# A change to a kernel

A Trainium2 kernel in raw Bass. Each change is traced through the code before it is run; then its result is given, and at the end why.

## The inputs

From the reference program:

~~~python
kernel_name = 'mk_hybrid_d1_jaxref_r4_e774d6'
~~~

The reference program's inputs, by name, type and shape:

~~~text
L0_attn_a_x: float32 [8, 2048, 256]
L0_attn_a_in_proj_w: float32 [512, 256]
L0_attn_a_sel_proj_w: float32 [2072, 256]
L0_attn_a_out_proj_w: float32 [256, 512]
L0_attn_a_A_log: float32 [8]
L0_attn_a_dt_bias: float32 [8]
L0_attn_a_rms_weight: float32 [512]
L0_attn_b_in_w: float32 [256, 768]
L0_attn_b_in_b: float32 [768]
L0_attn_b_short_w: float32 [768, 3]
L0_attn_b_short_b: float32 [768]
L0_attn_b_mlp_w1: float32 [3, 64]
L0_attn_b_mlp_b1: float32 [64]
L0_attn_b_mlp_w2: float32 [64, 64]
L0_attn_b_mlp_b2: float32 [64]
L0_attn_b_mlp_w3: float32 [64, 64]
L0_attn_b_mlp_b3: float32 [64]
L0_attn_b_mlp_wo: float32 [64, 256]
L0_attn_b_freq: float32 [1, 64]
L0_attn_b_filt_bias: float32 [256]
L0_attn_b_out_w: float32 [256, 256]
L0_attn_b_out_b: float32 [256]
L0_ffn_W_r: float32 [256, 256]
L0_ffn_W_k: float32 [256, 256]
L0_ffn_W_v: float32 [256, 256]
L0_ffn_mu_r: float32 [256]
L0_ffn_mu_k: float32 [256]
~~~

## The kernel

This version passes the check below. Parts that the changes do not touch are left out, as marked.

~~~python
import numpy as np
import concourse.bass as bass
from concourse import mybir
from collections import namedtuple
from contextlib import ExitStack
F32 = mybir.dt.float32
BF16 = mybir.dt.bfloat16
F32R = mybir.dt.float32r
ALU = mybir.AluOpType
ACT = mybir.ActivationFunctionType
BATCH, SEQ, DIM = 8, 2048, 256
HEADS, HEAD_U, STATE = 8, 64, 128
# ... lines 13 to 16 left out
KT = DIM // 128
GROUP = 4
# ... lines 19 to 21 left out
P_COS, P_SIN, P_A, P_G, P_RHO, P_W, P_EL, P_ET, P_ALL = 0, 8, 24, 40, 48, 56, 64, 72, 80
# ... lines 23 to 28 left out
def wait(eng, sem, value):
    if isinstance(value, int) and value <= 0:
        return
    eng.wait_ge(sem, value)
def over(ap, n):
    return ap.unsqueeze(len(ap.shape)).broadcast_to(list(ap.shape) + [n])
def normalise_tokens(nc, ctx, t):
    sb = lambda name, shape, dt=F32: ctx.enter_context(nc.sbuf_tensor(name, shape, dt))
# ... lines 37 to 42 left out
    xn, stats, mean_var = two("xn_g", [128, 4, DIM]), two("stats_g", [128, 4, 6]), two("mean_var_g", [128, 4, 2])
# ... lines 44 to 64 left out
    with nc.Block() as block:
# ... lines 66 to 106 left out
        def _(dve):
# ... lines 108 to 119 left out
            def normalise(n, g, v):
# ... lines 121 to 123 left out
                for q in range(4):
                    last = v_.tensor_scalar(xn[p][:, q, :], xg[v % R][:, q, :], mean_var[p][:, q, 0:1], rstd[p][:, q:q + 1],
# ... lines 126 to 136 left out
        def _(pe):
            pe.wait_ge(consts, 1)
            pe.wait_ge(w_in, 16)
            def transpose(n, g, v):
# ... lines 141 to 143 left out
                for k in range(KT):
                    for q in range(4):
                        last = nc.tensor.transpose(p_tr[p][k][:, q * TOK:(q + 1) * TOK],
                                                   xn[p][:, q, k * 128:(k + 1) * 128], t["ident"][:, :])
# ... lines 148 to 162 left out
        def _(act):
            def copy_and_store(n, g, v):
# ... lines 165 to 168 left out
                for k in range(KT):
                    last = nc.scalar.copy(xt[p][:, :, k, :], p_tr[p][k][:, :].rearrange("p (q t) -> p q t", q=4))
# ... lines 171 to 177 left out
def scan_parameters(nc, ctx, t):
    sb = lambda name, shape, dt=F32: ctx.enter_context(nc.sbuf_tensor(name, shape, dt))
# ... lines 180 to 186 left out
    pp = [ctx.enter_context(nc.psum_tensor(f"p_sp{k}", [128, COLS])) for k in range(4)]
# ... lines 188 to 192 left out
    with nc.Block() as block:
# ... lines 194 to 282 left out
        def _(act):
            s_ = nc.scalar
            act.wait_ge(dve_done, 1)
            s_.activation(arr["e1"][:, :], arr["m"][:, :], ACT.Exp, scale=-1.0)
            s_.activation(as3(arr["e2"][:, :]), t["scal"][:, :, 8:16], ACT.Exp, scale=-1.0)
            s_.activation(a_neg[:, :], a_neg[:, :], ACT.Exp)
            act.drain()
            s_.activation(arr["e1"][:, :], arr["e1"][:, :], ACT.Ln, bias=1.0)
            act.drain().then_inc(act_done, 1)
            act.wait_ge(dve_done, 4)
            s_.activation(arr["off"][:, :], arr["r"][:, :], ACT.Sin)
            s_.activation(arr["gam"][:, :], arr["m"][:, :], ACT.Sin)
            act.drain().then_inc(act_done, 1)
            act.wait_ge(pe_done, 2)
            s_.activation(col(P_EL), as3(pp[0][:, :]), ACT.Exp)
            s_.activation(col(P_W), as3(pp[1][:, :]), ACT.Exp)
            s_.activation(col(P_ET), as3(pp[3][:, :]), ACT.Exp)
            act.drain().then_inc(act_done, 1)
            act.wait_ge(pe_done, 3)
            s_.activation(el_rows[:, :, :], pp[2][:, :].rearrange("p (b n) -> p b n", b=BATCH), ACT.Exp)
# ... lines 303 to 318 left out
                nc.tensor.matmul(pp[1][:, c], t["after"][:, :], arr["a"][:, c], start=True, stop=True)
# ... lines 320 to 324 left out
def long_filter(nc, ctx, t):
    sb = lambda name, shape, dt=F32: ctx.enter_context(nc.sbuf_tensor(name, shape, dt))
# ... lines 327 to 403 left out
def mixer_and_first_ffn(nc, ctx, t):
    sb = lambda name, shape, dt=F32: ctx.enter_context(nc.sbuf_tensor(name, shape, dt))
    W4 = GROUP * STATE
    H64 = GROUP * HEAD_U
    QUAD = 4
    QUADS = TILES // QUAD
    SPAN = QUAD * TOK
    ident, ident_b, upto, after, mask = t["ident"], t["ident_b"], t["upto"], t["after"], t["mask"]
# ... lines 412 to 416 left out
    w_r, w_k, w_v, mu = t["w_r_sb"], t["w_k_sb"], t["w_v_sb"], t["mu_sb"]
    mu_rest = sb("mu_rest", [128, 2, KT])
# ... lines 419 to 422 left out
    with ExitStack() as early:
        stage = early.enter_context(nc.sbuf_tensor("stage", [128, KT, 2560 + INNER], F32))
        with nc.Block() as block:
            @block.sync
            def _(sp):
                by_k = lambda name: t[name].rearrange("(k p) n -> p k n", p=128)
                for dst, src in ((stage[:, :, 0:2048], by_k("w_bc")), (stage[:, :, 2048:2560], by_k("w_u")), (stage[:, :, 2560:], by_k("in_w")),
                                 (w_out[:, :, :], by_k("w_out")), (rms_w[:, :], t["rms_w"]), (in_b[:, :], t["in_b"]), (short[:, :, :], t["short"]),
                                 (mu[:, :, :], t["mu"]), (w_r[:, :, :], by_k("w_r")), (w_k[:, :, :], by_k("w_k")), (w_v[:, :, :], by_k("w_v"))):
                    sp.dma_start(dst, src).then_inc(s["weights_in"], 16)
            @block.scalar
            def _(act):
                s_ = nc.scalar
                act.wait_ge(s["weights_in"], 16 * 11)
                s_.copy(w_bc[0][:, :, :], stage[:, :, 0:2048])
                s_.copy(w_u[0][:, :, :], stage[:, :, 2048:2560])
                s_.copy(in_w[0][:, :, :], stage[:, :, 2560:])
                act.drain().then_inc(s["w_hi"], 1)
            @block.gpsimd
            def _(pool):
# ... lines 443 to 447 left out
                g_.tensor_scalar(mu_rest[:, :, :], mu[:, :, :], -1.0, 1.0, ALU.mult, ALU.add)
# ... lines 449 to 479 left out
    xn = {n: sb(f"xn_{n}", [128, QUAD, DIM]) for n in (1, 2)}
    minus_one = sb("minus_one", [128, 2])
    stats, mean_var, var_eps, rstd, minus_mean, shift = ({n: sb(f"{what}_{n}", [128] + shape) for n in (1, 2)} for what, shape in (
        ("stats", [QUAD, 6]), ("mean_var", [QUAD, 2]), ("var_eps", [QUAD]), ("rstd", [QUAD]), ("minus_mean", [QUAD]), ("shift", [QUAD])))
    x_rk, x_last, x_before = sb("x_rk", [128, 2, KT, SPAN]), sb("x_last", [128, KT]), sb("x_before", [128, KT])
    k_sq, gate = sb("k_sq", [128, KT, SPAN]), sb("gate", [128, QUAD, DIM])
    x2T = two("x2T", [128, KT, SPAN], F32R)
    conv, vx = sb("conv", [128, 6, SPAN]), sb("vx", [128, KT, SPAN])
    up_last, up_kept, up_before, halo, halo_more = (sb(n, [128, 6, 2]) for n in ("up_last", "up_kept", "up_before", "halo", "halo_more"))
    bank = [ctx.enter_context(nc.psum_tensor(f"bank{k}", [128, 512], F32)) for k in range(8)]
    p_bc, p_tr, p_arg, p_gram, p_y, p_post = bank[0:2], bank[2], bank[3], bank[4], bank[5], bank[6:8]
    p_state = p_arg
    names = ("project_b project_c rotate_b rotate_c turn_b turn_c over_b over_c copy_b copy_c steps logs exp diagonal own gram mix outputs take_y "
             "values gate_values weigh_values new_state fade carry_state split_hi split_rest sum_over mean_sq square_y pair_sums scan_rstd project_out "
             "residual1 rstd1 norm1 xn_over first_column shifted mixed key relu key_sq receptance tanh value gated residual2 rstd2 norm2 "
             "x2n_over x2_hi x2_lo widen took taps halo short_filter setup pool_go load_xnT0 load_xnT1 load_par0 load_par1 load_x0 load_x1 load_el0 load_el1 "
             "store_x2 store_x0 store_vx").split()
# ... lines 497 to 505 stand in the diff
            step, i = step[:-1], 2 * i + int(step[-1])
        each = 16 if step.startswith(("load", "store")) else 1
        wait(eng, s[step], min(i + 1, PER_QUAD.get(step, QUAD) * QUADS) * each if isinstance(i, int) else (i + 1) * each)
    def wait_loaded(eng, what, w):
        wait(eng, s[f"{what}{w.p}"], 16 * ((w.n - w.p) // 2 + 1) if isinstance(w.n, int) else 8 * (w.n + (2 - w.p)))
    BANK_TR = (("over_c1", "copy_c1", 1, -1), ("over_b1", "copy_b1", 1, -1), ("over_c0", "copy_c0", 1, 0), ("over_b0", "copy_b0", 1, 0))
# ... lines 512 to 524 stand in the diff
            for m, (_, reader, each, off) in enumerate(uses):
                wait_for(eng, reader, each * (n - (0 if m < at else 1)) + off)
        else:
            _, reader, each, off = uses[at - 1]
            wait_for(eng, reader, each * n + (off - (0 if at else each)))
    BC = "bc"
    heads = lambda ap: ap.rearrange("p (h n) -> p h n", h=GROUP)
    all_heads = lambda ap: ap.rearrange("p (h n) -> p h n", h=HEADS)
    turned = lambda w, g, c: turned_c[g] if c else turned_b[g][w.q % 2]
    param = lambda at, w: par[w.p][:, w.q, at:at + HEADS]
    of_group = lambda at, w, g: par[w.p][:, w.q, at + g * GROUP:at + (g + 1) * GROUP]
    SPLIT = [(p, q, k) for p, q in ((1, 0), (0, 1), (0, 0)) for k in range(KT)]
    PEELED, AHEAD = 4, 2
    Place = namedtuple("Place", "n q p")
    def rounds(eng, body):
        def one(n, u):
            known = isinstance(n, int)
            def tile(q, lag, step, *args):
                if not known or 0 <= QUAD * n + q - lag < TILES:
                    step(QUAD * n + (q - lag), Place(n + (q - lag) // QUAD, (q - lag) % QUAD, (u + (q - lag) // QUAD) % 2), *args)
            def quad(lag, step, *args):
                if not known or 0 <= n - lag < QUADS:
                    step(n - lag, (u - lag) % 2, *args)
# ... lines 548 to 555 left out
    with nc.Block() as block:
        @block.sync
        def _(sp):
# ... lines 559 to 590 left out
            def store_x2(n, pp):
                block_at, last = at(n * BLOCK), at(2 * n + 1)
                wait_for(sp, "residual2", last)
                sp.dma_start(rows("x2_dram", block_at), x[pp][:, :, :]).then_inc(s["store_x2"], 16)
            def store_conv(n, pp):
                tok_at, done = at(n * SPAN), at(n * 1)
                wait_for(sp, "short_filter", done)
                sp.dma_start(flat["x0T_dram"][:, :, bass.ds(tok_at, SPAN)], conv[:, 0:KT, :]).then_inc(s["store_x0"], 16)
                sp.dma_start(flat["vxT_dram"][:, :, bass.ds(tok_at, SPAN)], vx[:, :, :]).then_inc(s["store_vx"], 16)
            for i in range(2):
                load_xnT(i, Place(0, i, 0))
            load_par(0, 0)
            def body(tile, quad, n):
                for q in range(QUAD):
                    tile(q, -2, load_xnT)
                    tile(q, 0, load_el)
                    if q == 0:
                        quad(2, store_x2)
# ... lines 609 to 615 stand in the diff
                wait_for(sp, step, QUADS - 1)
        @block.tensor
        def _(pe):
            mm, tp = nc.tensor.matmul, nc.tensor.transpose
            pe.wait_ge(s["setup"], 1)
            def project_bc(i, w, g, c):
                wait_for(pe, "split_rest", i)
                wait_for(pe, f"rotate_{BC[c]}{1 - g}", i - 1 + g)
                for n, (p, q, k) in enumerate(SPLIT):
                    last = mm(p_bc[c][:, :], xnT[w.q % 2][p][:, k, :], w_bc[q][:, k, c * 1024 + g * W4:c * 1024 + (g + 1) * W4],
                              start=(n == 0), stop=(n == len(SPLIT) - 1))
                last.then_inc(s[f"project_{BC[c]}"], 1)
            def decay_logs(i, w, g):
                wait_for(pe, f"steps{g}", i)
                bank_read(pe, BANK_ARG, f"logs{g}", i)
                mm(p_arg[:, :], after_r[:, :], steps[0][:, :], start=True, stop=False)
                mm(p_arg[:, :], after_r[:, :], steps[1][:, :], start=False, stop=False)
                mm(p_arg[:, :], ident_b[:, :], mask[:, :].unsqueeze(1).broadcast_to([128, GROUP, TOK]),
# ... lines 634 to 676 left out
                              start=True, stop=True)
                last.then_inc(s["new_state"], 1)
            def sum_over(j, w, n, q):
                wait_for(pe, "pair_sums", j)
                bank_read(pe, BANK_POST[Y_BANK[q]], f"sum_over{q}", n)
                mm(p_post[Y_BANK[q]][:, 0:1], y_sum[:, :], t["ones"][:, 0:1], start=True, stop=True).then_inc(s["sum_over"], 1)
            def project_out(j, w, n, q):
                wait_for(pe, "take_y1", j)
                bank_read(pe, BANK_POST[OUT_BANK[q]], f"project_out{q}", n)
                for k in range(4):
                    last = mm(p_post[OUT_BANK[q]][:, 0:DIM], yT[w.q % 2][:, k * TOK:(k + 1) * TOK], w_out[:, k, :], start=(k == 0), stop=(k == 3))
                last.then_inc(s["project_out"], 1)
            def xn_over(n, pp):
                wait_for(pe, "norm1", 2 * n + 1)
                for k in range(KT):
                    bank_read(pe, BANK_POST[k], f"xn{k}", n + 1)
                    for q in range(QUAD):
# ... lines 694 to 705 stand in the diff
                        last = mm(p_post[1 - h][:, q * DIM:(q + 1) * DIM], x_rk[:, 0, k, (2 * h + q) * TOK:(2 * h + q + 1) * TOK], w_r[:, k, :],
                                  start=(k == 0), stop=(k == KT - 1))
                last.then_inc(s["receptance"], 1)
            def value(n, pp, h):
                wait_for(pe, "key_sq", 2 * n + 1)
                bank_read(pe, BANK_POST[1 - h], f"value{h}", n + 1)
                for q in range(2):
                    for e in range(KT):
                        last = mm(p_post[1 - h][:, q * DIM:(q + 1) * DIM], k_sq[:, e, (2 * h + q) * TOK:(2 * h + q + 1) * TOK], w_v[:, e, :],
                                  start=(e == 0), stop=(e == KT - 1))
                last.then_inc(s["value"], 1)
            def x2n_over(n, pp):
                wait_for(pe, "norm2", 2 * n + 1)
                for k in range(KT):
                    bank_read(pe, BANK_POST[k], f"x2n{k}", n + 2)
                    for q in range(QUAD):
                        last = tp(p_post[k][:, q * TOK:(q + 1) * TOK], xn[2][:, q, k * 128:(k + 1) * 128], ident[:, :])
                    last.then_inc(s["x2n_over"], 1)
            def widen(n, pp, e):
                wait_for(pe, "x2_lo", 2 * n + 1)
                bank_read(pe, BANK_POST[W_BANK[e]], f"widen{e}", n + 2)
                for m, (p, q, k) in enumerate(SPLIT):
                    last = mm(p_post[W_BANK[e]][:, :], in_w[q][:, k, e * 128:(e + 1) * 128], x2T[p][:, k, :],
                              start=(m == 0), stop=(m == len(SPLIT) - 1))
                last.then_inc(s["widen"], 1)
            def body(tile, quad, n):
                for q in range(QUAD):
                    tile(q, 0, project_bc, 0, 1)
                    tile(q, 0, project_bc, 0, 0)
                    if q == 3:
                        quad(1, receptance, 0)
# ... lines 737 to 743 left out
                    if q == 2:
                        quad(1, xn_over)
                    if q == 3:
                        quad(1, receptance, 1)
# ... lines 748 to 753 left out
                    if q == 3:
                        quad(1, value, 0)
# ... lines 756 to 761 left out
                    if q == 2:
                        quad(1, key, 0)
                    if q == 3:
                        quad(1, value, 1)
# ... lines 766 to 775 left out
                    if q == 2:
                        quad(1, key, 1)
# ... lines 778 to 780 left out
        def _(act):
            s_ = nc.scalar
            def split_xnT(i, w):
# ... lines 784 to 786 left out
                s_.copy(xnT[w.q % 2][0][:, :, :], xnT_raw[w.q % 2][:, :, :]).then_inc(s["split_hi"], 1)
            def exponentials(i, w, g):
                wait_for(act, f"logs{g}", i)
                wait_for(act, f"mix{g}", i - 1)
                s_.activation(decay[g][:, :], p_arg[:, :], ACT.Exp).then_inc(s["exp"], 1)
            def own_diagonal(i, w, g):
                wait_loaded(act, "load_par", w)
                wait_for(act, f"own{g}", i - 1)
                for h in range(GROUP):
                    last = s_.activation(own[g][:, h * TOK:(h + 1) * TOK], ident[:, :], ACT.Identity,
                                         scale=par[w.p][:, w.q, P_RHO + g * GROUP + h:P_RHO + g * GROUP + h + 1])
                last.then_inc(s["diagonal"], 1)
            def copy_turned(i, w, g, c):
                wait_for(act, f"over_{BC[c]}{g}", i)
                wait_for(act, f"gram{g}", i - 1)
                if c == 1:
                    wait_for(act, f"outputs{g}", i - 1)
                s_.copy(turned_t[g][c][:, :], p_tr[:, :]).then_inc(s[f"copy_{BC[c]}"], 1)
            def square_y(j, w):
                wait_for(act, "take_y1", j)
                wait_for(act, "pair_sums", j - 1)
                s_.activation(y_sq[:, :], yT[w.q % 2][:, :], ACT.Square, scale=float((HEADS * HEAD_U) ** -0.5)).then_inc(s["square_y"], 1)
            def mean_square(j, w, q):
                wait_for(act, "sum_over", j)
                wait_for(act, "scan_rstd", j - 1)
                s_.activation(ms_eps[:, :], p_post[Y_BANK[q]][:, 0:1], ACT.Identity, bias=rms_eps[:, :]).then_inc(s["mean_sq"], 1)
            def normalised(n, pp, which, half):
                wait_for(act, f"rstd{which}", 2 * n + half)
                wait_for(act, "xn_over" if which == 1 else "x2n_over", 2 * (n - 1) + 1)
# ... lines 816 to 830 stand in the diff
                s_.activation(k_sq[:, e, :], p_post[e][:, :], ACT.Relu).then_inc(s["relu"], 1)
                act.drain()
                s_.activation(k_sq[:, e, :], k_sq[:, e, :], ACT.Square).then_inc(s["key_sq"], 1)
            def tanh(n, pp, h):
                wait_for(act, "receptance", 2 * n + h)
                wait_for(act, "residual2", 2 * (n - 1) + h)
                s_.activation(gate[:, 2 * h:2 * h + 2, :], p_post[1 - h][:, :].rearrange("p (q c) -> p q c", q=2), ACT.Tanh, scale=0.5).then_inc(s["tanh"], 1)
            def x2_hi(n, pp, k):
                wait_for(act, "x2n_over", 2 * n + k)
                wait_for(act, "widen", 6 * (n - 1) + 5)
                s_.copy(x2T[0][:, k, :], p_post[k][:, :]).then_inc(s["x2_hi"], 1)
            def take_up(n, pp, e):
                wait_for(act, "widen", 6 * n + e)
                wait_for(act, "halo", n)
                wait_for(act, "short_filter", n - 1)
                if e < KT:
                    wait_for(act, "store_x0", n - 1)
                column = p_post[W_BANK[e]]
                s_.activation(up_last[:, e, :], column[:, SPAN - 2:SPAN], ACT.Identity, bias=in_b[:, e:e + 1])
                s_.activation(conv[:, e, :], column[:, :], ACT.Identity, scale=short[:, e, 2:3], bias=all_taps_b[:, e:e + 1]).then_inc(s["took"], 1)
            split_xnT(0, Place(0, 0, 0))
            def body(tile, quad, n):
                for q in range(QUAD):
                    tile(q, -1, split_xnT)
                    tile(q, 1, exponentials, 1)
                    tile(q, 2, square_y)
                    tile(q, 0, own_diagonal, 0)
                    if q == 3:
                        quad(1, tanh, 0)
                    tile(q, 1, copy_turned, 1, 1)
                    tile(q, 1, copy_turned, 1, 0)
                    tile(q, 2, mean_square, q)
                    if q == 0:
                        quad(2, normalised, 2, 1)
# ... lines 865 to 872 stand in the diff
                    tile(q, 0, own_diagonal, 1)
                    if q == 0:
                        quad(2, x2_hi, 0)
                        quad(2, x2_hi, 1)
                    if q == 1:
                        quad(2, take_up, 3)
                    if q == 0:
                        quad(2, take_up, 0)
                    if q == 1:
                        quad(2, take_up, 4)
                    if q == 2:
                        quad(1, relu_squared, 0)
                    tile(q, 0, copy_turned, 0, 1)
                    tile(q, 0, copy_turned, 0, 0)
                    if q == 0:
                        quad(2, take_up, 1)
                    if q == 1:
# ... lines 890 to 898 left out
        def _(pool):
# ... lines 900 to 902 left out
            g_.memset(x_last[:, :], 0.0)
# ... lines 904 to 927 left out
            def decay_values(i, w):
                wait_for(pool, "gate_values", i)
# ... lines 930 to 935 left out
                                 ALU.mult).then_inc(s["fade"], 1)
            def pair_sums(j, w):
                wait_for(pool, "square_y", j)
                wait_for(pool, "sum_over", j - 1)
                g_.tensor_tensor(half_sum[:, :], y_sq[:, 0:256], y_sq[:, 256:512], ALU.add)
                pool.drain()
                g_.tensor_tensor(y_sum[:, :], half_sum[:, 0:128], half_sum[:, 128:256], ALU.add).then_inc(s["pair_sums"], 1)
            def scan_rstd(j, w):
                wait_for(pool, "mean_sq", j)
                wait_for(pool, "residual1", j - 1)
                g_.tensor_tensor(y_rstd[:, :], ms_eps[:, :], t["minus_half"][:, 0:1], ALU.pow).then_inc(s["scan_rstd"], 1)
            def layer_rstd(n, pp, which, half):
                wait_for(pool, f"residual{which}", 4 * n + 2 * half + 1 if which == 1 else 2 * n + half)
                wait_for(pool, f"norm{which}", 2 * (n - 1) + half)
                c = slice(2 * half, 2 * half + 2)
                g_.tensor_tensor(rstd[which][:, c], var_eps[which][:, c], t["minus_half"][:, 0:2], ALU.pow)
                g_.tensor_tensor(minus_mean[which][:, c], mean_var[which][:, c, 0], minus_one[:, :], ALU.mult)
# ... lines 953 to 959 stand in the diff
                g_.tensor_tensor(x_before[:, :], x_last[:, :], keep[:, bass.ds(n, 1)].broadcast_to([128, KT]), ALU.mult)
                pool.drain()
                g_.tensor_tensor(x_rk[:, :, :, 0], x_before[:, :].unsqueeze(1).broadcast_to([128, 2, KT]), mu_rest[:, :, :],
                                 ALU.mult).then_inc(s["first_column"], 1)
            def before_filter(n, pp):
                wait_for(pool, "took", 6 * (n - 1) + 5)
                wait_for(pool, "short_filter", n - 1)
                pool.sem_inc(s["pool_go"], 1)
                g_.tensor_tensor(up_kept[:, :, :], up_last[:, :, :], keep[:, bass.ds(n, 1)].unsqueeze(2).broadcast_to([128, 6, 2]), ALU.mult)
                pool.drain()
                g_.tensor_tensor(up_before[:, :, :], up_kept[:, :, :], over(in_b[:, :], 2), ALU.subtract)
                pool.drain()
                g_.tensor_tensor(halo_more[:, :, 0], up_before[:, :, 0], short[:, :, 0], ALU.mult)
                g_.tensor_tensor(halo[:, :, 0], up_before[:, :, 1], short[:, :, 1], ALU.mult)
                g_.tensor_tensor(halo[:, :, 1], up_before[:, :, 1], short[:, :, 0], ALU.mult)
                pool.drain()
                g_.tensor_tensor(halo[:, :, 0], halo[:, :, 0], halo_more[:, :, 0], ALU.add).then_inc(s["halo"], 1)
            split_xnT(0, Place(0, 0, 0))
# ... lines 978 to 988 stand in the diff
                    tile(q, 1, fade_state)
                    if q == 0:
                        quad(2, before_filter)
                    tile(q, 2, scan_rstd)
                    tile(q, 0, add_turned, 1, 1)
                    tile(q, 0, masked_steps, 1)
                    tile(q, 0, add_own, 0)
                    tile(q, 0, add_turned, 1, 0)
                    if q == 1:
                        quad(1, layer_rstd, 1, 1)
                        quad(1, first_column)
                    if q == 3:
                        quad(0, layer_rstd, 1, 0)
                        quad(1, layer_rstd, 2, 0)
            rounds(pool, body)
        @block.vector
        def _(dve):
# ... lines 1006 to 1016 left out
            def gate_values(i, w):
# ... lines 1018 to 1020 left out
                v_.tensor_tensor(all_heads(u_g[:, :]), all_heads(p_gram[:, :]), over(param(P_G, w), HEAD_U), ALU.mult).then_inc(s["gate_values"], 1)
# ... lines 1022 to 1036 left out
                wait_for(dve, "fade", i)
                wait_for(dve, "new_state", i)
                v_.tensor_tensor(state[1 - w.q % 2][:, :], p_state[:, :], state[1 - w.q % 2][:, :], ALU.add).then_inc(s["carry_state"], 1)
            def moments(which, places, src, by):
                for q in places:
                    v_.bn_stats(stats[which][:, q, :], src[:, q, :])
                dve.drain()
                for q in places:
                    v_.bn_aggr(mean_var[which][:, q, :], stats[which][:, q, :])
                dve.drain()
                c = slice(places[0], places[-1] + 1)
                v_.tensor_scalar(var_eps[which][:, c], mean_var[which][:, c, 1], LN_EPS, None, ALU.add).then_inc(s[by], 1)
            def residual1(j, w, n, q):
                wait_for(dve, "project_out", j)
                wait_for(dve, "scan_rstd", j)
                wait_loaded(dve, "load_x", w)
                wait_for(dve, "rstd1", 2 * (w.n - 1) + w.q // 2)
                v_.scalar_tensor_tensor(out=x[w.p][:, w.q, :], in0=p_post[OUT_BANK[q]][:, 0:DIM], scalar=y_rstd[:, :], in1=x[w.p][:, w.q, :],
# ... lines 1055 to 1067 stand in the diff
                part = gate[:, 2 * h:2 * h + 2, :]
                v_.scalar_tensor_tensor(out=part, in0=part, scalar=1.0, in1=p_post[1 - h][:, :].rearrange("p (q c) -> p q c", q=2),
                                        op0=ALU.add, op1=ALU.mult).then_inc(s["gated"], 1)
            def residual2(n, pp, h):
                dve.drain()
                wait_for(dve, "norm1", 2 * n + 1)
                wait_for(dve, "rstd2", 2 * (n - 1) + h)
                part = x[pp][:, 2 * h:2 * h + 2, :]
                v_.scalar_tensor_tensor(out=part, in0=gate[:, 2 * h:2 * h + 2, :], scalar=0.5, in1=part, op0=ALU.mult, op1=ALU.add)
                dve.drain()
                moments(2, [2 * h, 2 * h + 1], x[pp], "residual2")
            def x2_lo(n, pp, k):
                wait_for(dve, "x2_hi", 2 * n + k)
                v_.tensor_tensor(x2T[1][:, k, :], p_post[k][:, :], x2T[0][:, k, :].bitcast(F32), ALU.subtract).then_inc(s["x2_lo"], 1)
            def taps(n, pp, e):
                wait_for(dve, "took", 6 * n + e)
                for back in (1, 2):
                    last = v_.scalar_tensor_tensor(out=conv[:, e, back:], in0=p_post[W_BANK[e]][:, 0:SPAN - back], scalar=short[:, e, 2 - back:3 - back],
                                                   in1=conv[:, e, back:], op0=ALU.mult, op1=ALU.add)
                    if back == 1:
                        dve.drain()
                last.then_inc(s["taps"], 1)
            def short_filter(n, pp):
                dve.drain()
                wait_for(dve, "halo", n)
                v_.tensor_tensor(conv[:, :, 0:2], conv[:, :, 0:2], halo[:, :, :], ALU.add)
                dve.drain()
                wait_for(dve, "store_vx", n - 1)
                by_tile = lambda ap: ap.rearrange("p k (q n) -> p (k q) n", n=TOK)
# ... lines 1097 to 1103 stand in the diff
                        quad(2, residual2, 1)
                    if q == 1:
# ... lines 1106 to 1112 stand in the diff
                    if q == 0:
                        quad(2, x2_lo, 0)
                        quad(2, x2_lo, 1)
# ... lines 1116 to 1123 stand in the diff
                    if q == 3:
                        quad(1, gated, 0)
                    tile(q, 0, rotate, 1, 0)
# ... lines 1127 to 1136 stand in the diff
            rounds(dve, body)
def long_convolution(nc, ctx, t):
    sb = lambda name, shape, dt=F32: ctx.enter_context(nc.sbuf_tensor(name, shape, dt))
    sem = lambda name: ctx.enter_context(nc.semaphore(name))
    U, Q, SLOTS = 4, 4, 8
    H, LAGS64 = TOK // 2, 2 * CHUNKS
    PAIRS, BODY = DIM // 2, Q * U // 2
    ident = t["ident"]
    skip = sb("skip", [128, DIM])
    QTR, AHEAD = H // 2, 2
    toep = [sb(f"toep{u}", [128, SEQ + QTR]) for u in range(SLOTS)]
    PARTS = {"dve": (0, 1152), "act": (1152, SEQ)}
    vt = [sb(f"vt{p}", [128, U, TOK]) for p in range(Q)]
    x0t = [sb(f"x0t{p}", [128, U, TOK]) for p in range(Q)]
    sig = [sb(f"sig{p}", [128, BATCH, 1 + LAGS64]) for p in range(2)]
    skipped = [sb(f"skipped{p}", [128, TOK]) for p in range(4)]
    odd_y = [sb(f"odd_y{p}", [H, 2, 2 * TILES]) for p in range(2)]
# ... lines 1154 to 1164 left out
    def copy_upper(eng, name, copy, it, place):
        slot, (a, b) = place % SLOTS, PARTS[name]
        eng.wait_ge(toep_in[slot], 32 * (BODY // SLOTS * it + place // SLOTS) + 32)
        copy(toep[slot][QTR:2 * QTR, a:b], toep[slot][0:QTR, a + QTR:b + QTR])
        copy(toep[slot][H + QTR:H + 2 * QTR, a:b], toep[slot][H:H + QTR, a + QTR:b + QTR]).then_inc(upper_by[name], 1)
# ... lines 1170 to 1172 left out
    with nc.Block() as block:
# ... lines 1174 to 1192 left out
        def _(act):
            at = lambda n: n if isinstance(n, int) else act.snap(n)
            flat = {n: t[n].rearrange("c t n -> (c t n)") for n in ("vxT_dram", "x0T_dram", "yT_dram")}
            QUAD = U * TILES * TOK
# ... lines 1197 to 1204 left out
            def copy_signal(n, p):
                act.wait_ge(sig_over, n + 1)
                wait(act, conv_ready, n - 1)
                for c in range(2):
                    for h in range(2):
                        last = nc.scalar.copy(sig[p][c * H:(c + 1) * H, :, 1 + h::2],
                                              p_sig[p][0:H, (2 * c + h) * TILES:(2 * c + h + 1) * TILES].rearrange("p (b c) -> p b c", b=BATCH))
                last.then_inc(sig_ready, 1)
            def copy_odd_sums(n, p):
                wait(act, conv_ready, n + 1)
                wait(act, ys_ready, n - 1)
                for c in range(2):
                    last = nc.scalar.copy(odd_y[p][:, c, :], p_y[p][c][H:2 * H, 0:2 * TILES])
                last.then_inc(odd_ready, 1)
            act.wait_ge(ready, 1)
            def body(it, first=False, last=False):
                for place in range(BODY):
                    n = BODY * it + place
                    copy_signal(n, place % 2)
                    if not (last and place + AHEAD >= BODY):
                        copy_upper(act, "act", nc.scalar.copy, it, place + AHEAD)
# ... lines 1226 to 1236 left out
            for place in range(AHEAD):
                copy_upper(act, "act", nc.scalar.copy, 0, place)
# ... lines 1239 to 1348 left out
def project_and_second_ffn(nc, ctx, t):
    sb = lambda name, shape, dt=F32: ctx.enter_context(nc.sbuf_tensor(name, shape, dt))
    two = lambda name, shape: [sb(f"{name}_{p}", shape) for p in range(2)]
    names = ("weights2_in setup2 bias2 project2 add2 rstd2nd norm2nd xn2nd_over copy2nd_xT first_column difference mix2nd "
# ... lines 1353 to 1358 left out
    w_r, w_k, w_v, mu = t["w_r_sb"], t["w_k_sb"], t["w_v_sb"], t["mu_sb"]
# ... lines 1360 to 1365 left out
    xn, xT, dx = two("xn3", [128, DIM]), two("xT3", [128, KT, TOK + 1]), two("dx3", [128, KT, TOK])
    x_r, x_k, tanh_r, k_sq = two("x_r3", [128, KT, TOK]), two("x_k3", [128, KT, TOK]), two("tanh3", [128, DIM]), two("k_sq3", [128, KT, TOK])
    k_pos, gated = two("k_pos3", [128, 256]), two("gated3", [128, DIM])
    bank = [ctx.enter_context(nc.psum_tensor(f"bank3_{k}", [128, 512], F32)) for k in range(8)]
    p_proj, p_tr, p_rk, p_v = bank[0:2], bank[2:4], bank[4:6], bank[6:8]
    def wait_for(eng, step, i):
        wait(eng, s[step], i + 1)
# ... lines 1373 to 1388 left out
    with nc.Block() as block:
# ... lines 1390 to 1415 left out
        def _(pool):
# ... lines 1417 to 1427 left out
            def layer_rstd(g, v):
# ... lines 1429 to 1432 left out
            def first_column(g, v):
# ... lines 1434 to 1437 left out
                g_.tensor_tensor(xT[p][:, :, 0], xT[1 - p][:, :, TOK], before, ALU.mult).then_inc(s["first_column"], 1)
# ... lines 1439 to 1444 left out
            def body(on):
                on(0, add_bias)
                on(2, difference)
                on(0, layer_rstd)
                on(1, first_column)
            rounds(pool, body)
        @block.scalar
        def _(act):
            s_ = nc.scalar
            def copy_xT(g, v):
# ... lines 1455 to 1458 left out
                wait_for(act, "first_column", i - 1)
                s_.copy(xT[p][:, :, 1:TOK + 1], p_tr[p][:, 0:DIM].rearrange("p (k n) -> p k n", k=KT)).then_inc(s["copy2nd_xT"], 1)
            def r_and_k(g, v):
# ... lines 1462 to 1465 left out
                s_.activation(k_pos[p][:, :], p_rk[p][:, DIM:512], ACT.Relu)
                act.drain()
                s_.activation(k_sq[p][:, :, :], k_pos[p][:, :].rearrange("p (k n) -> p k n", k=KT), ACT.Square)
                s_.activation(tanh_r[p][:, :], p_rk[p][:, 0:DIM], ACT.Tanh, scale=0.5).then_inc(s["r_and_k2"], 1)
# ... lines 1470 to 1474 left out
        def _(pe):
# ... lines 1476 to 1484 left out
            def xn_over(g, v):
# ... lines 1486 to 1488 left out
                for k in range(KT):
                    last = tp(p_tr[p][:, k * TOK:(k + 1) * TOK], xn[p][:, k * 128:(k + 1) * 128], ident[:, :])
# ... lines 1491 to 1502 left out
            def value(g, v):
# ... lines 1504 to 1509 left out
            def body(on):
                on(0, project)
                on(3, receptance_key)
                on(4, value)
                on(1, xn_over)
            rounds(pe, body)
        @block.vector
        def _(dve):
# ... lines 1518 to 1531 left out
            def normalise(g, v):
# ... lines 1533 to 1535 left out
                v_.tensor_scalar(xn[p][:, :], x3[v % R][:, :], mean_var[p][:, 0:1], rstd[p][:, :], ALU.subtract, ALU.mult).then_inc(s["norm2nd"], 1)
            def shift_mix(g, v):
# ... lines 1538 to 1540 left out
                for k in range(KT):
                    for which, dst in enumerate((x_r[p], x_k[p])):
                        last = v_.scalar_tensor_tensor(out=dst[:, k, :], in0=dx[p][:, k, :], scalar=mu[:, which, k:k + 1],
                                                       in1=xT[p][:, k, 0:TOK], op0=ALU.mult, op1=ALU.add)
                last.then_inc(s["mix2nd"], 1)
            def output(g, v):
# ... lines 1547 to 1549 left out
                v_.scalar_tensor_tensor(out=gated[p][:, :], in0=tanh_r[p][:, :], scalar=1.0, in1=p_v[p][:, 0:DIM], op0=ALU.add, op1=ALU.mult)
                dve.drain()
                wait(dve, *in_slot(stored, 16, g, v, SLOTS))
                v_.scalar_tensor_tensor(out=out[v % SLOTS][:, :], in0=gated[p][:, :], scalar=0.5, in1=x3[v % R][:, :], op0=ALU.mult, op1=ALU.add).then_inc(s["output2"], 1)
# ... lines 1554 to 1591 left out
_OWN = ("x", "w_scal", "dt_bias", "A_log", "pos", "mlp_w1", "mlp_w2", "mlp_w3", "mlp_wo", "freq_b", "decay",
        "w_u", "w_bc", "w_out", "rms_w", "w_r", "w_k", "w_v", "mu", "in_w", "in_b", "short", "filt_bias", "out_w", "out_b")
def kernel(**inputs):
# ... lines 1595 to 1608 left out
    arrays = {
# ... lines 1610 to 1619 left out
        "mu": _np.stack([a["ffn_mu_r"].reshape(KT, 128).T, a["ffn_mu_k"].reshape(KT, 128).T], axis=1),
# ... lines 1621 to 1630 left out
~~~

## The check

Each version is built for the chip and then run in the instruction-level simulator with its race detector on. The run must end, and the outputs must be finite and agree with the reference within bounds. A version can fail by a data race, a semaphore race, a deadlock, NaN or inf, wrong values, a read of memory that it has not written, or a refusal by the build. The simulator fills memory that was never written with NaN and refuses most reads of bytes that still belong to an earlier tile.

## Change 1, to the kernel above

~~~diff
--- before.py
+++ after.py
@@ -497,9 +497,10 @@
     BY_GROUP = set(names[:19])
     s |= {n: ctx.enter_context(nc.semaphore(n)) for n in names}
     PER_QUAD = dict.fromkeys(("store_x2", "store_x0", "store_vx", "first_column", "halo", "short_filter"), 1)
-    PER_QUAD |= dict.fromkeys(("rstd1", "norm1", "xn_over", "shifted", "mixed", "key", "relu", "key_sq", "receptance", "tanh", "value", "gated",
+    PER_QUAD |= dict.fromkeys(("rstd1", "norm1", "xn_over", "key", "relu", "key_sq", "receptance", "tanh", "value", "gated",
                                "residual2", "rstd2", "norm2", "x2n_over", "x2_hi", "x2_lo", "load_xnT0", "load_xnT1", "load_el0", "load_el1"), 2)
     PER_QUAD |= dict.fromkeys(BY_GROUP, 2 * QUAD)
+    PER_QUAD |= dict.fromkeys(("shifted", "mixed"), 4)
     PER_QUAD |= dict.fromkeys(("widen", "took", "taps"), 6)
     def wait_for(eng, step, i):
         if step[:-1] in BY_GROUP:
@@ -512,13 +513,13 @@
     BANK_ARG = (("logs0", "exp0", 1, 0), ("new_state", "carry_state", 1, -1), ("logs1", "exp1", 1, 0))
     BANK_GRAM = (("gram0", "mix0", 1, -1), ("gram1", "mix1", 1, -1), ("values", "gate_values", 1, 0))
     BANK_Y = (("outputs0", "take_y0", 1, -1), ("outputs1", "take_y1", 1, -1))
-    Y_BANK, OUT_BANK, W_BANK = (1, 0, 1, 0), (1, 0, 1, 1), (0, 1, 1, 0, 1, 0)
+    Y_BANK, OUT_BANK, W_BANK = (1, 0, 1, 1), (1, 0, 1, 1), (0, 1, 1, 0, 1, 0)
     y_use, out_use = [(f"sum_over{q}", "mean_sq", 4, q - 2) for q in range(4)], [(f"project_out{q}", "residual1", 4, q - 2) for q in range(4)]
     w_use = [(f"widen{e}", "taps", 6, e - 12) for e in range(6)]
-    x2n_use, xn_use = [(f"x2n{k}", "x2_lo", 2, k - 4) for k in range(2)], [(f"xn{k}", "mixed", 2, k - 2) for k in range(2)]
+    x2n_use, xn_use = [(f"x2n{k}", "x2_lo", 2, k - 4) for k in range(2)], [(f"xn{k}", "mixed", 4, k - 2) for k in range(2)]
     key_use, r_use, v_use = ([(f"{what}{h}", by, 2, h - 2) for h in range(2)] for what, by in (("key", "relu"), ("receptance", "tanh"), ("value", "gated")))
-    BANK_POST = ((x2n_use[0], w_use[0], y_use[1], w_use[3], out_use[1], w_use[5], xn_use[0], key_use[0], y_use[3], r_use[1], v_use[1]),
-                 (y_use[0], x2n_use[1], out_use[0], w_use[1], w_use[2], w_use[4], y_use[2], xn_use[1], out_use[2], key_use[1], r_use[0], v_use[0], out_use[3]))
+    BANK_POST = ((x2n_use[0], w_use[0], y_use[1], w_use[3], out_use[1], w_use[5], xn_use[0], key_use[0], r_use[1], v_use[1]),
+                 (y_use[0], x2n_use[1], out_use[0], w_use[1], w_use[2], w_use[4], y_use[2], xn_use[1], out_use[2], key_use[1], r_use[0], y_use[3], v_use[0], out_use[3]))
     def bank_read(eng, uses, key, n):
         at = [name for name, _, _, _ in uses].index(key)
         if isinstance(n, int):
@@ -609,7 +610,7 @@
                     if q == 1:
                         quad(-1, load_par)
                         quad(0, load_x)
-                    if q == 2:
+                    if q == 3:
                         quad(2, store_conv)
             rounds(sp, body)
             for step in ("store_x2", "store_x0", "store_vx"):
@@ -694,12 +695,12 @@
                         last = tp(p_post[k][:, q * TOK:(q + 1) * TOK], xn[1][:, q, k * 128:(k + 1) * 128], ident[:, :])
                     last.then_inc(s["xn_over"], 1)
             def key(n, pp, e):
-                wait_for(pe, "mixed", 2 * n + 1)
                 bank_read(pe, BANK_POST[e], f"key{e}", n + 1)
                 for k in range(KT):
                     last = mm(p_post[e][:, :], w_k[:, k, e * 128:(e + 1) * 128], x_rk[:, 1, k, :], start=(k == 0), stop=(k == KT - 1))
                 last.then_inc(s["key"], 1)
             def receptance(n, pp, h):
+                wait_for(pe, "mixed", 4 * n + 3)
                 bank_read(pe, BANK_POST[1 - h], f"receptance{h}", n + 1)
                 for q in range(2):
                     for k in range(KT):
@@ -816,15 +817,15 @@
                 for q in (2 * half, 2 * half + 1):
                     last = s_.activation(xn[which][:, q, :], x[pp][:, q, :], ACT.Identity, scale=rstd[which][:, q:q + 1], bias=shift[which][:, q:q + 1])
                 last.then_inc(s[f"norm{which}"], 1)
-            def earlier_token(n, pp, k):
+            def earlier_token(n, pp, which, k):
                 wait_for(act, "xn_over", 2 * n + k)
-                wait_for(act, "key", 2 * (n - 1) + 1)
-                wait_for(act, "receptance", 2 * (n - 1) + 1)
-                wait_for(act, "first_column", n)
-                s_.copy(x_last[:, k:k + 1], p_post[k][:, SPAN - 1:SPAN])
-                for which in range(2):
-                    last = s_.activation(x_rk[:, which, k, 1:SPAN], p_post[k][:, 0:SPAN - 1], ACT.Identity, scale=mu_rest[:, which, k:k + 1])
-                last.then_inc(s["shifted"], 1)
+                if which:
+                    wait_for(act, "key", 2 * (n - 1) + 1)
+                    wait_for(act, "first_column", n)
+                    s_.copy(x_last[:, k:k + 1], p_post[k][:, SPAN - 1:SPAN])
+                else:
+                    wait_for(act, "receptance", 2 * (n - 1) + 1)
+                s_.activation(x_rk[:, which, k, 1:SPAN], p_post[k][:, 0:SPAN - 1], ACT.Identity, scale=mu_rest[:, which, k:k + 1]).then_inc(s["shifted"], 1)
             def relu_squared(n, pp, e):
                 wait_for(act, "key", 2 * n + e)
                 wait_for(act, "value", 2 * (n - 1) + 1)
@@ -865,8 +866,9 @@
                     if q == 1:
                         quad(2, take_up, 2)
                     if q == 2:
-                        quad(1, earlier_token, 0)
-                        quad(1, earlier_token, 1)
+                        for which in (1, 0):
+                            for k in range(KT):
+                                quad(1, earlier_token, which, k)
                     if q == 3:
                         quad(1, tanh, 1)
                     tile(q, 0, exponentials, 0)
@@ -953,7 +955,7 @@
                 pool.drain()
                 g_.tensor_tensor(shift[which][:, c], minus_mean[which][:, c], rstd[which][:, c], ALU.mult).then_inc(s[f"rstd{which}"], 1)
             def first_column(n, pp):
-                wait_for(pool, "shifted", 2 * (n - 1) + 1)
+                wait_for(pool, "shifted", 4 * (n - 1) + 3)
                 wait_for(pool, "key", 2 * (n - 1) + 1)
                 wait_for(pool, "receptance", 2 * (n - 1) + 1)
                 pool.sem_inc(s["pool_go"], 1)
@@ -978,11 +980,11 @@
             def body(tile, quad, n):
                 for q in range(QUAD):
                     tile(q, -1, split_xnT)
-                    if q == 0:
-                        quad(2, layer_rstd, 2, 1)
                     tile(q, 1, add_own, 1)
                     tile(q, 2, pair_sums)
                     tile(q, 0, masked_steps, 0)
+                    if q == 0:
+                        quad(2, layer_rstd, 2, 1)
                     tile(q, 0, add_turned, 0, 1)
                     tile(q, 1, decay_values)
                     tile(q, 0, add_turned, 0, 0)
@@ -1055,13 +1057,11 @@
                                         op0=ALU.mult, op1=ALU.add)
                 dve.drain()
                 moments(1, [w.q], x[w.p], "residual1")
-            def mix_tokens(n, pp, k):
-                wait_for(dve, "shifted", 2 * n + k)
+            def mix_tokens(n, pp, which, k):
+                wait_for(dve, "shifted", 4 * n + 2 * (1 - which) + k)
                 wait_for(dve, "first_column", n)
-                for which in range(2):
-                    last = v_.scalar_tensor_tensor(out=x_rk[:, which, k, :], in0=p_post[k][:, :], scalar=mu[:, which, k:k + 1],
-                                                   in1=x_rk[:, which, k, :], op0=ALU.mult, op1=ALU.add)
-                last.then_inc(s["mixed"], 1)
+                v_.scalar_tensor_tensor(out=x_rk[:, which, k, :], in0=p_post[k][:, :], scalar=mu[:, which, k:k + 1],
+                                        in1=x_rk[:, which, k, :], op0=ALU.mult, op1=ALU.add).then_inc(s["mixed"], 1)
             def gated(n, pp, h):
                 wait_for(dve, "value", 2 * n + h)
                 wait_for(dve, "tanh", 2 * n + h)
@@ -1097,7 +1097,6 @@
                 v_.tensor_tensor(by_tile(vx[:, :, :])[:, :, ::-1], by_tile(conv[:, 4:6, :]), by_tile(conv[:, 2:4, :]), ALU.mult).then_inc(s["short_filter"], 1)
             def body(tile, quad, n):
                 for q in range(QUAD):
-                    tile(q, 1, gate_values)
                     tile(q, 0, rotate, 0, 1)
                     tile(q, 0, rotate, 0, 0)
                     if q == 0:
@@ -1106,7 +1105,6 @@
                         quad(2, taps, 1)
                     if q == 2:
                         quad(2, taps, 5)
-                        quad(2, short_filter)
                     tile(q, 1, weigh_gram, 0)
                     tile(q, 0, rotate, 1, 1)
                     tile(q, 1, weigh_gram, 1)
@@ -1116,8 +1114,9 @@
                     if q == 1:
                         quad(2, taps, 2)
                     if q == 2:
-                        quad(1, mix_tokens, 0)
-                        quad(1, mix_tokens, 1)
+                        for which in (1, 0):
+                            for k in range(KT):
+                                quad(1, mix_tokens, which, k)
                     tile(q, 1, take_y, 0)
                     if q == 1:
                         quad(2, taps, 3)
@@ -1127,10 +1126,13 @@
                     tile(q, 1, carry_state)
                     tile(q, 2, residual1, n, q)
                     tile(q, 1, take_y, 1)
+                    tile(q, 0, gate_values)
                     if q == 0:
                         quad(2, taps, 0)
                     if q == 1:
                         quad(2, taps, 4)
+                    if q == 2:
+                        quad(2, short_filter)
                     if q == 3:
                         quad(1, gated, 1)
                         quad(1, residual2, 0)
~~~

### Trace

1. The hunks in order.
 - `PER_QUAD`: `shifted` and `mixed` go from 2 to 4.
 - `Y_BANK[3]`: 0 to 1. `xn_use` becomes `("xn{k}", "mixed", 4, k - 2)`. `y_use[3]` moves from list 0 to list 1, between `r_use[0]` and `v_use[0]`.
 - SP: `store_conv` moves from q 2 to q 3.
 - PE: `key` loses its `mixed` wait; `receptance` gains `mixed` 4n+3.
 - ACT: `earlier_token` is split by `which`, one `shifted` increment each, and called in the order (1,0), (1,1), (0,0), (0,1).
 - Pool: `first_column` gets a new `shifted` count; `layer_rstd` 2,1 moves after `masked_steps` 0.
 - DVE: `mix_tokens` is split the same way; `gate_values` goes from lag 1 at the slot's start to lag 0 near its end; `short_filter` moves later in slot 2.

2. Do the `mixed` counts name the right instructions? DVE increments once per call, so quad n gives index 4n for (1,0), 4n+1 for (1,1), 4n+2 for (0,0) and 4n+3 for (0,1). `key(n,0)` calls `bank_read` with n+1; the entry before `key0` is `xn0`, giving 4(n+1)−2 = 4n+2. For n=0 the wait is for 3 increments: both `which=1` results and both DVE reads of bank 0. `key` reads only `x_rk[:, 1, k, :]`, so it is covered.

3. What covers `key1` in the symbolic round, where only `uses[at - 1]` is awaited? Its predecessor is `out_use[2]`, reader `residual1`. `key0` has already waited for 4n+2 on the same PE queue, and `project_out2` waits through `xn1` for 4n+3. The `x_rk[:, 1]` data and bank 1 are both covered. In integer rounds every entry is awaited, with the clamp at 4·QUADS, the true total.

4. Does `receptance` see finished `x_rk[:, 0]`? It waits for `mixed` 4n+3, count 4n+4, the last of the quad. `first_column` waits for `shifted` 4(n−1)+3, also the last of its quad. These counts close.

5. Are `x_rk` and `x_last` protected from overwriting? `which=1` waits `key` 2(n−1)+1 and `first_column` n before writing `x_last` and `x_rk[:, 1]`. `which=0` waits `receptance` 2(n−1)+1, the reader of `x_rk[:, 0]`. Column 0 belongs to Pool and ACT writes `1:SPAN`. Both `x_last` copies precede `shifted` 4n+3, on which the next `first_column` waits. No overwrite is left open.

6. Is the `y3` position consistent with PE order? `receptance` 0 is the first thing after `project_bc` in slot 3, so `sum_over` comes later; the call itself is left out. The old list placed y3 before `r_use[1]`, hence before the printed `receptance` 1, which precedes `value` 0. So r0, y3, v0 agrees with that order. `sum_over` then waits `tanh` 2(n+1)−2 for the old n; ACT runs `tanh` 0 before `mean_square` in slot 3. `value` 0 waits `mean_sq`, whose read is now in bank 1. Neither a cycle nor an overlap follows.

7. Can the earlier `gate_values` block DVE for ever? `BANK_GRAM` has offsets −1, −1, 0, so in slot i PE does gram of i−1 and then `values(i)`. DVE has both `weigh_gram` calls of i−1 before the new place. The work now behind it is `taps` 0, `taps` 4, `short_filter`, `gated` 1 and `residual2` 0. `taps` 0 is needed by y1 in slot 1, `taps` 4 by y2 in slot 2, `gated` 1 by `x2n0` in the next round. None of these is needed by PE in the same slot before `values(i)`. The readers of `u_g` for i−1 and the waits of `gate_values` are partly left out; the printed `take_y` 1 for i−1 does precede it. No deadlock is shown.

8. Does moving `short_filter` break `conv` or `vx`? `taps` 5 still precedes it in slot 2, and it begins with `dve.drain()` and waits `halo` and `store_vx` n−1. SP's `store_conv` waits `short_filter` n, then stores. ACT's next `take_up` waits `short_filter` n−1 and `store_x0` n−1. On Pool, `layer_rstd` 2,1 now follows `pair_sums`, which helps `mean_square`, and ACT's `normalised` 2,1 comes after both. These moves close.

9. Do ACT and DVE ever read one PSUM bank together? Before, ACT made both reads of `p_post[k]` and only then incremented `shifted`, so DVE's `mix_tokens` of k began after ACT had left bank k. Now, for n=0, ACT performs `earlier_token` (1,0) on bank 0 and increments `shifted` to 1. DVE's mix (1,0) waits for index 0 and starts reading `in0=p_post[0][:, :]`. ACT goes on to (1,1) on bank 1, then to (0,0), which again reads `p_post[0][:, 0:SPAN - 1]`.

10. Does any line hold ACT's (0,0) until DVE's mix (1,0) ends? Its waits are `xn_over` 2n+k and, in the `else` branch, `receptance` 2(n−1)+1. Neither follows from the current quad's `mixed`. DVE's wait `4 * n + 2 * (1 - which) + k` orders mix (0,0) after ACT's (0,0), but not ACT's (0,0) after mix (1,0). The same holds for bank 1: ACT's (0,1) against DVE's mix (1,1). All 128 partitions are involved, so the quadrants are the same.

11. Is that harmless because both sides read? The Trainium skill's page "PSUM — Partial Sum Buffer" says no: ScalarE and VectorE on one bank and quadrant collide, reads against reads included, with an error and wrong data. By that page a semaphore must separate them per bank.

12. Could timing always keep them apart? By the VectorE page's cycle table, DVE's mix takes about (120+512)/0.96 = 658 ns and ACT about (172+512)/1.2 = 570 ns. With the extra `x_last` copy before (1,1), ACT reaches bank 0 again at roughly 700 ns, near the end of mix (1,0). DVE then holds bank 1 until about 1,350 ns, while ACT finishes (0,0) at about 1,290 ns and enters bank 1. Overlap there is likely, and it repeats for each quad.

13. Weighing: counts, bank order, moved stores and `gate_values` show no failure. The open fault is the unordered ACT/DVE access to `p_post[k]`, present in every quad. The remaining doubt is whether the detector counts a read against a read; if it does not, the values come out right and the version would pass. The forecast is a PSUM bank conflict between `earlier_token` with `which=0` and `mix_tokens` with `which=1`.

Verdict before the run: it fails with a data race (chance of passing: 40 in 100).

### Result

The version failed with a data race.

~~~text
PsumBankConflict: PSUM bank conflict (core 0): DVE READ(bank6) and the earlier Activation READ(bank6) both use PSUM bank 6, partitions 0-31, and nothing orders them: the earlier instruction is Activation instruction #230 and engine DVE is only synchronized with Activation instructions through #227.
Prior Instruction I-9012 : ACT Activation wait:S[xn_over]>=1 out=[dt.float32@x_rk_set+1:[[2048, 128], [1, 511]]] in=[dt.float32@bank6_set:[[512, 128], [1, 511]], 0, dt.float32@mu_rest_set:[[4, 128], [1, 1]], 0] func=ActivationFunctionType.Identity  update:S[shifted]++1
Current Instruction I-13174 : DVE TensorScalarPtr wait:S[first_column]>=1 out=[dt.float32@x_rk_set+1024:[[2048, 128], [1, 512]]] in=[dt.float32@bank6_set:[[512, 128], [1, 512]], dt.float32@mu_sb_set+2:[[4, 128], [1, 1]], dt.float32@x_rk_set+1024:[[2048, 128], [1, 512]]] op0=AluOpType.mult reverse0=False op1=AluOpType.add reverse1=False apply_transpose=False is_tensor_scalar_addr=False is_scalar_tensor_tensor=True is_tensor_tensor_scan=False negate_second_output=False  update:S[mixed]++1
~~~

## Trying a fix

Steps 9 and 10 found this. On bank6, `p_post[0]`, Activation #230 writes `x_rk_set+1`, so it is `earlier_token` (0,0). The DVE read writes `x_rk_set+1024`, mix (1,0), ordered only through #227. Mix (1,k) must wait for both ACT reads of bank k; an ACT wait could risk a cycle.

~~~diff
--- before.py
+++ after.py
@@ -1059,5 +1059,5 @@
                 moments(1, [w.q], x[w.p], "residual1")
             def mix_tokens(n, pp, which, k):
-                wait_for(dve, "shifted", 4 * n + 2 * (1 - which) + k)
+                wait_for(dve, "shifted", 4 * n + 2 + k)
                 wait_for(dve, "first_column", n)
                 v_.scalar_tensor_tensor(out=x_rk[:, which, k, :], in0=p_post[k][:, :], scalar=mu[:, which, k:k + 1],
~~~

Index 4n+2+k is ACT's second and last read of bank k, so every mix on that bank follows both reads; bank 7 is mended with bank 6. ACT gains no wait, and DVE needs only the ACT steps that the original `mix_tokens` needed, so no new cycle appears. The order of the mixes and the later users' `mixed` counts stay. The remaining risk is a hidden fault from the moved `gate_values`, whose waits are partly left out. Chance of passing: 82 in 100.

The patched version passed the check.

The run confirms that ordering both mixes of a bank after ACT's reads removes the conflict; the patched version was not run on a chip. It cures the fault, giving up the early start of the `which=1` mixes. "second and last read" is false: with the `x_last` copy it is the third. Mix (1,0) also newly needs ACT's (1,1). The risk of a cycle from an ACT wait rests on left-out lines and stays untested.

## Why change 1 failed

The rule is from the PSUM skill page: ScalarE and VectorE may not use one bank and quadrant together, reads included. Before the change, `last.then_inc(s["shifted"], 1)` stood after all of ACT's reads of bank k, so the DVE wait for `2 * n + k` kept the two engines apart.

A chip would be harmed where the reads overlap: the page measured `PSUM_COLLISION` and wrong read data. This kernel's overlap on a chip is not run.

The trace in hindsight. The forecast of the trace was right, and steps 9 and 10 decided it. Step 9 has a small miscount: "both reads of `p_post[k]`" were three, since `s_.copy(x_last[:, k:k + 1], ...)` reads the bank too; step 12 does count that copy.

The message settles step 13's doubt whether a read against a read counts. Steps 3, 6 and 7 rest partly on left-out calls of `project_out`, `sum_over` and the `values` code. The patched version keeps the moved `gate_values` and `short_filter` calls, the new `Y_BANK` and the moved `layer_rstd`, and they pass together in the simulator; no run tested one of them alone. Bank 1's matching conflict in step 10 is not named by the message and is likely; the patched wait covers it too.

To carry over. When a step that reads one PSUM bank several times is split so that its semaphore rises before the last read, check whether the other engine released by it reads or writes that bank, in the same quadrant, before the later reads are done. On trn2 a ScalarE read and a VectorE read of the same bank and quadrant already collide when they happen at the same time.
